# A change to a kernel

A Trainium2 kernel in raw Bass. Each change is traced through the code before it is run; then its result is given, and at the end why.

## The inputs

From the reference program:

~~~python
kernel_name = 'mk_audio_tower_d1_tok_audfeat256_r4_011a84'
~~~

The reference program's inputs, by name, type and shape:

~~~text
x: float32 [8, 375, 64]
L0_tok_l_in_w: float32 [192, 64]
L0_tok_l_in_b: float32 [192]
L0_tok_l_out_w: float32 [64, 64]
L0_tok_l_out_b: float32 [64]
L0_tok_ln1_g: float32 [64]
L0_tok_ln1_b: float32 [64]
L0_tok_ff_w1: float32 [256, 64]
L0_tok_ff_b1: float32 [256]
L0_tok_ff_w2: float32 [64, 256]
L0_tok_ff_b2: float32 [64]
L0_tok_ln2_g: float32 [64]
L0_tok_ln2_b: float32 [64]
L0_tok_m_in_w: float32 [192, 64]
L0_tok_m_in_b: float32 [192]
L0_tok_m_out_w: float32 [64, 64]
L0_tok_m_out_b: float32 [64]
L0_attn_W_Q: float32 [64, 64]
L0_attn_W_K: float32 [64, 64]
L0_attn_W_V: float32 [64, 64]
L0_ffn_Wq_pk: float32 [64, 512]
L0_ffn_pk_keys: float32 [2, 64, 8, 32]
L0_ffn_Wq: float32 [64, 512]
L0_ffn_keys_table: float32 [32768, 64]
L0_ffn_values_table: float32 [32768, 64]
L0_ffn_Wo: float32 [512, 64]
~~~

## The kernel

This version passes the check below. Parts that the changes do not touch are left out, as marked.

~~~python
from contextlib import ExitStack
import concourse.bass as bass
from concourse import mybir
import numpy as np
ALU = mybir.AluOpType
ACT = mybir.ActivationFunctionType
AX = mybir.AxisListType
F32 = mybir.dt.float32
F16 = mybir.dt.float16
BF16 = mybir.dt.bfloat16
B, L, D = 8, 375, 64
NPAIR = B // 2
KSIZE = 32
LOUT = L - KSIZE + 1
NF = L // 2 + 1
S = NF + 1
XCH = 3
XROWS = L // XCH
H = 8
DH = D // H
QT = ((0, 95), (95, 94))
EPS = 1e-5
TT = ((0, 128), (128, 128), (256, 88))
NT = len(TT)
DFF = 4 * D
NKEY = 64
TOPK = 16
DKEY = 32
NCH = NKEY * NKEY // 128
NCAND = 100
NEG = -3.0e38
FAR = -30000.0
DELTA = 1.5e-6
CONST = {}
_at = 0
for _n, _w in (("dft", XCH * 2 * NF), ("pe", S), ("eye", 128), ("mean", 128), ("head", H), ("rot", 128),
               ("cos", LOUT), ("sin", LOUT), ("decay", LOUT), ("causal", 128), ("sel", 2 * 8 * 128)):
    CONST[_n] = (_at, _at + _w)
    _at += _w
NCONST = _at
WT = {}
_at = 0
for _n, _w in (("q1", 128), ("k1", 128), ("v1", 128), ("o1", 128), ("q2", 128), ("k2", 128), ("v2", 128),
               ("o2", 128), ("f1", DFF), ("f2", 2 * D), ("rq", 128), ("rk", 128), ("rv", 128)):
    WT[_n] = (_at, _at + _w)
    _at += _w
NWT = _at
BIAS = {n: i for i, n in enumerate(("bq1", "bk1", "bv1", "bo1", "g1", "b1", "fb1a", "fb1b", "fb2", "g2", "b2",
                                    "bq2", "bk2", "bv2", "bo2"))}
NBIAS = len(BIAS)
def audio_tower(nc, consts, xrows, xcols, weights, biases, pkw, wq, wo, tables, out):
    with ExitStack() as ctx:
        def sb(name, shape, dt=F32):
            return ctx.enter_context(nc.sbuf_tensor(name, shape, dt))
        ps = ctx.enter_context(nc.psum_tensor("ps", [128, 8, 512], F32))
# ... lines 56 to 61 left out
        def const(name):
            return cst[:, CONST[name][0]:CONST[name][1]]
        def weight(name):
            return wts[:, WT[name][0]:WT[name][1]]
        def bias(name):
            return bia[:, BIAS[name]:BIAS[name] + 1]
# ... lines 68 to 70 left out
def token_mixer(nc, ps, hT, const, weight, bias, epst, cst, wts, bia, consts, xrows, xcols, weights, biases):
    with ExitStack() as ctx:
        def sb(name, shape, dt=F32):
            return ctx.enter_context(nc.sbuf_tensor(name, shape, dt))
        def sem(name):
            return ctx.enter_context(nc.semaphore(name))
# ... lines 77 to 88 left out
        P = sb("P", [95, 2, 4, S])
        Z = sb("Z", [95, 2, 4])
        rz = sb("rz", [95, 2, 4])
        PT = sb("PT", [95, 2, 2, 4 * 95])
# ... lines 93 to 128 left out
        ahead = (score_done, on_ready, oT_ready, pt_ready, ptr_done, rz_ready, exp_done, ot_mm)
        two = [slice(0, 2), slice(2, 4)]
        def bank2(b, width=S):
            return ps[:, b, 0:2 * width].rearrange("p (a s) -> p a s", a=2)
        with nc.Block() as block:
            @block.sync
            def _(sp_):
                for count in ahead:
                    sp_.sem_inc(count, 1)
                sp_.dma_start(xr[:, :, :].rearrange("p c n -> p (c n)"), xrows.rearrange("p c b d -> p (c b d)")).then_inc(s_x, 16)
                sp_.dma_start(cst[:, :], consts).then_inc(s_const, 16)
                sp_.dma_start(xT[:, :, :], xcols).then_inc(s_x, 16)
            @block.gpsimd
            def _(pool):
                pool.wait_ge(s_x, 32)
                nc.gpsimd.tensor_copy(src[:, :, 0:1], xT[:, :, L - 1:L]).then_inc(last_done, 1)
                pool.wait_ge(k_ready, 2)
                with pool.Fori(0, NPAIR) as p:
                    pool.wait_ge(score_done, 8 * p + 1)
                    nc.gpsimd.tensor_copy(kp[:, :], kT[:, bass.ds(p, 1), :].rearrange("p a s -> p (a s)")).then_inc(kp_ready, 1)
            @block.tensor
            def _(pe):
                def layer_norm(k, x, ready, n_ready, n):
                    for g in range(2):
                        pe.wait_ge(ready, n_ready + g)
                        nc.tensor.matmul(ps[:, g, 0:2 * S], const("mean"), x[:, two[g], :], start=True, stop=True).then_inc(mean_mm, 1)
                    for g in range(2):
                        pe.wait_ge(sqr_done, 2 * k + g + 1)
                        nc.tensor.matmul(ps[:, 2 + g, 0:2 * S], const("mean"), sqr[:, two[g], :], start=True, stop=True).then_inc(var_mm, 1)
# ... lines 158 to 178 left out
                with pe.Fori(0, NPAIR) as p:
                    def scores(t):
                        qt, b2, hf = t // 4, (t // 2) % 2, t % 2
                        q0, n = QT[qt]
                        rows = slice(64 * b2, 64 * b2 + 64)
                        for j in range(4):
                            mm = nc.tensor.matmul(ps[0:n, 2 * hf + j // 2, (j % 2) * S:(j % 2 + 1) * S],
                                                  qz[rows, 4 * hf + j, q0:q0 + n], kp[rows, :],
                                                  start=True, stop=True)
                        mm.then_inc(score_done, 1)
                    def values(t):
                        qt, b2, hf = t // 4, (t // 2) % 2, t % 2
                        n = QT[qt][1]
                        pe.wait_ge(pt_ready, 8 * p + t + 2)
                        pe.wait_ge(on_ready, 8 * p + max(t - 1, 0) + 1)
                        if t in (1, 5):
                            pe.wait_ge(oT_ready, 2 * p + t // 4 + 1)
# ... lines 196 to 278 left out
            def _(act):
                def deviations(k):
                    for g in range(2):
                        act.wait_ge(cen_done, 2 * k + g + 1)
                        nc.scalar.activation(sqr[:, two[g], :], cen[:, two[g], :], ACT.Square).then_inc(sqr_done, 1)
                    for g in range(2):
                        act.wait_ge(var_mm, 2 * k + g + 1)
                        nc.scalar.activation(rstd[:, two[g], :], bank2(2 + g), ACT.Sqrt, bias=epst[:, :]).then_inc(std_done, 1)
# ... lines 287 to 299 left out
                with act.Fori(0, NPAIR) as p:
                    for t in range(8):
                        qt, b2, hf = t // 4, (t // 2) % 2, t % 2
                        n = QT[qt][1]
                        act.wait_ge(ebias_done, 8 * p + t + 1)
                        act.wait_ge(ptr_done, 8 * p + max(t - 1, 0) + 1)
                        act.wait_ge(rz_ready, 8 * p + max(t - 1, 0) + 1)
                        for j in range(4):
                            a = nc.scalar.activation(P[0:n, hf, j, :], ps[0:n, 2 * hf + j // 2, (j % 2) * S:(j % 2 + 1) * S],
# ... lines 309 to 338 left out
            def _(dve):
                V = nc.vector
                def layer_norm(k, gain, shift):
                    for g in range(2):
                        dve.wait_ge(mean_mm, 2 * k + g + 1)
                        V.tensor_tensor(cen[:, two[g], :], x1[:, two[g], :], bank2(g), ALU.subtract).then_inc(cen_done, 1)
                    for g in range(2):
                        dve.wait_ge(std_done, 2 * k + g + 1)
                        V.reciprocal(rstd[:, two[g], :], rstd[:, two[g], :]).then_inc(rstd_done, 1)
                        dve.wait_ge(rstd_done, 2 * k + g + 1)
                        V.scalar_tensor_tensor(sqr[:, two[g], :], cen[:, two[g], :], gain, rstd[:, two[g], :], ALU.mult, ALU.mult).then_inc(norm_done, 1)
                        dve.wait_ge(norm_done, 2 * k + g + 1)
                        V.tensor_scalar(x1[:, two[g], :], sqr[:, two[g], :], shift, None, ALU.add).then_inc(ln_done, 1)
# ... lines 352 to 365 left out
                with dve.Fori(0, NPAIR) as p:
# ... lines 367 to 369 left out
                    def normalise(t):
                        qt, b2, hf = t // 4, (t // 2) % 2, t % 2
                        n = QT[qt][1]
                        dve.wait_ge(pv_done, 8 * p + t + 1)
                        if t % 4 == 0:
                            dve.wait_ge(ot_mm, 2 * p + t // 4 + 1)
                        V.tensor_tensor(On[0:n, 64 * b2 + 32 * hf:64 * b2 + 32 * hf + 32].rearrange("p (h d) -> p h d", h=4),
                                        ps[0:n, 6 + hf, 0:32].rearrange("p (h d) -> p h d", h=4),
                                        rz[0:n, hf, :, None].to_broadcast([n, 4, DH]), ALU.mult).then_inc(on_ready, 1)
                    def spread(t):
                        n = QT[t // 4][1]
                        hf = t % 2
                        dve.wait_ge(exp_done, 8 * p + t + 2)
                        V.reciprocal(rz[0:n, hf, :], Z[0:n, hf, :]).then_inc(rz_ready, 1)
                        dve.wait_ge(ptr_done, 8 * p + t + 2)
                        V.tensor_copy(PT[:, hf, :, :], ps[0:95, 4:6, 0:380]).then_inc(pt_ready, 1)
                    for t in range(8):
# ... lines 387 to 391 left out
                        dve.wait_ge(max_done, 8 * p + t + 1)
                        dve.wait_ge(exp_done, 8 * p + max(t - 1, 0) + 1)
                        V.tensor_scalar(ebias[0:n, hf, :], negmax[0:n, hf, :], DH ** -0.5, None, ALU.mult).then_inc(ebias_done, 1)
                        if t >= 2:
# ... lines 396 to 418 left out
                dve.wait_ge(om_done, 1)
                V.tensor_reduce(m2[:, :], s2[:, :, :], AX.X, ALU.max).then_inc(soft2, 1)
                dve.wait_ge(soft2, 1)
                V.tensor_tensor(s2[:, :, :], s2[:, :, :], m2[:, :, None].to_broadcast([H, B, S]), ALU.subtract).then_inc(soft2, 1)
# ... lines 423 to 442 left out
                dve.wait_ge(plus_done, 1)
                V.tensor_scalar(sp[:, 1, :], sp[:, 0, :], 0.0, None, ALU.max).then_inc(plus_done, 1)
                dve.wait_ge(plus_done, 2)
                V.scalar_tensor_tensor(sp[:, 2, :], sp[:, 1, :], 2.0, sp[:, 0, :], ALU.mult, ALU.subtract).then_inc(plus_done, 1)
                dve.wait_ge(plus_done, 5)
                V.tensor_tensor(sp[:, 5, :], sp[:, 4, :], sp[:, 1, :], ALU.add).then_inc(plus_done, 1)
                dve.wait_ge(plus_done, 6)
                V.tensor_scalar(sp[:, 6, :], sp[:, 5, :], 0.1, 0.01, ALU.mult, ALU.max).then_inc(plus_done, 1)
                dve.wait_ge(plus_done, 7)
                V.tensor_scalar(tau[:, 0, :], sp[:, 6, :], 1.0, None, ALU.min).then_inc(tau_step, 1)
# ... lines 453 to 475 left out
def retention(nc, ps, hT, x2T, epst, const, weight):
    with ExitStack() as ctx:
        def sb(name, shape, dt=F32):
            return ctx.enter_context(nc.sbuf_tensor(name, shape, dt))
        def sem(name):
            return ctx.enter_context(nc.semaphore(name))
# ... lines 482 to 495 left out
        def flat(a):
            return a.rearrange("p a s -> p (a s)")
        with nc.Block() as block:
            @block.tensor
            def _(pe):
                def layer_norm(k, ready, first):
                    for p in range(NPAIR):
                        if ready is not None:
                            pe.wait_ge(ready, first + 2 * p)
                        nc.tensor.matmul(ps[:, p, 0:LOUT], const("mean"), hT[:, p, :], start=True, stop=True).then_inc(mean_mm, 1)
                    for p in range(NPAIR):
                        pe.wait_ge(sqr_done, NPAIR * k + p + 1)
                        nc.tensor.matmul(ps[:, 4 + p, 0:LOUT], const("mean"), sqr[:, p, :], start=True, stop=True).then_inc(var_mm, 1)
# ... lines 509 to 527 left out
                def scores(b):
                    p, rows = b // 2, slice(64 * (b % 2), 64 * (b % 2) + 64)
                    pe.wait_ge(rot_ready, NPAIR + p + 1)
                    if b == 0:
                        pe.wait_ge(v_ready, NT)
                        pe.wait_ge(sin_done, 2 * NPAIR)
                    if b >= 2:
                        pe.wait_ge(dec_ready, NT * (b - 1))
                    for t, (t0, n) in enumerate(TT):
                        nc.tensor.matmul(ps[0:n, 3 * (b % 2) + t, 0:LOUT - t0], rqk[rows, 1, p, t0:t0 + n],
                                         rqk[rows, 0, p, t0:LOUT], start=True, stop=True).then_inc(score_mm, 1)
                def mix(b):
                    p, b2 = b // 2, b % 2
                    pe.wait_ge(dec_ready, NT * (b + 1))
                    if b >= 2:
                        pe.wait_ge(ret_done, b - 1)
                    for t, (t0, n) in enumerate(TT):
                        mm = nc.tensor.matmul(ps[64 * b2:64 * b2 + 64, 6 + b2, t0:LOUT],
                                              rv[0:n, t, 128 * p + 64 * b2:128 * p + 64 * b2 + 64],
                                              dec[0:n, b2, t, 0:LOUT - t0], start=(t == 0), stop=(t == NT - 1))
                    mm.then_inc(ret_mm, 1)
# ... lines 549 to 556 left out
                def deviations(k):
                    for p in range(NPAIR):
                        act.wait_ge(cen_done, NPAIR * k + p + 1)
                        nc.scalar.activation(sqr[:, p, :], cen[:, p, :], ACT.Square).then_inc(sqr_done, 1)
                    for p in range(NPAIR):
                        act.wait_ge(var_mm, NPAIR * k + p + 1)
                        nc.scalar.activation(rstd[:, p, :], ps[:, 4 + p, 0:LOUT], ACT.Sqrt, bias=epst[:, :]).then_inc(std_done, 1)
# ... lines 564 to 573 left out
            def _(pool):
                for w in range(2):
                    for p in range(NPAIR):
                        pool.wait_ge(raw_ready, NPAIR * w + p + 1)
                        if w == 1:
                            pool.wait_ge(rot_ready, p + 1)
                        nc.gpsimd.tensor_tensor(rcos[:, p, :], raw[:, w, p, :], const("cos"), ALU.mult).then_inc(cos_done, 1)
            @block.vector
            def _(dve):
                V = nc.vector
                def layer_norm(k):
                    for p in range(NPAIR):
                        dve.wait_ge(mean_mm, NPAIR * k + p + 1)
                        V.tensor_tensor(cen[:, p, :], hT[:, p, :], ps[:, p, 0:LOUT], ALU.subtract).then_inc(cen_done, 1)
                    for p in range(NPAIR):
                        dve.wait_ge(std_done, NPAIR * k + p + 1)
                        V.reciprocal(rstd[:, p, :], rstd[:, p, :]).then_inc(rstd_done, 1)
                        dve.wait_ge(rstd_done, NPAIR * k + p + 1)
                        V.tensor_tensor(x2T[:, p, :], cen[:, p, :], rstd[:, p, :], ALU.mult).then_inc(ln_done, 1)
# ... lines 593 to 600 left out
                def decay(b):
                    for t, (t0, n) in enumerate(TT):
                        dve.wait_ge(score_mm, NT * b + t + 1)
                        if b >= 2:
                            dve.wait_ge(ret_mm, b - 1)
                        V.tensor_tensor(dec[0:n, b % 2, t, 0:LOUT - t0], ps[0:n, 3 * (b % 2) + t, 0:LOUT - t0],
                                        const("decay")[0:n, 0:LOUT - t0], ALU.mult).then_inc(dec_ready, 1)
                def add(b):
                    rows = slice(64 * (b % 2), 64 * (b % 2) + 64)
                    dve.wait_ge(ret_mm, b + 1)
                    V.tensor_tensor(hT[rows, b // 2, :], hT[rows, b // 2, :], ps[rows, 6 + b % 2, 0:LOUT], ALU.add).then_inc(ret_done, 1)
# ... lines 612 to 617 left out
def product_key_attention(nc, ps, hT, x2T, const, pkw, wq, wo, tables, out):
    with ExitStack() as ctx:
        def sb(name, shape, dt=F32):
            return ctx.enter_context(nc.sbuf_tensor("k_" + name, shape, dt))
        def sem(name):
            return ctx.enter_context(nc.semaphore("k_" + name))
        NDC = NCH // 2
        WINDOW = (0, 2, 3, 1)
# ... lines 626 to 648 left out
        aS = sb("aS", [128, NT, 2, 2, 32])
        spl = sb("spl", [128, NT, 5, 2, 32], F16)
        X = sb("X", [128, 2, 4, LOUT], F16)
        E = sb("E", [128, 2, 2, LOUT])
        W = sb("W", [128, 4, 2, LOUT])
# ... lines 654 to 657 left out
        P = sb("P", [128, NT, LOUT])
# ... lines 659 to 661 left out
        PT = sb("PT", [128, NT, LOUT])
# ... lines 663 to 670 left out
        a_step, low_step, high_ready, low_ready, x_mm, x_ready = (
            sem("a_step"), sem("low_step"), sem("high_ready"), sem("low_ready"), sem("x_mm"), sem("x_ready"))
        log_mm, e_done, w_done, main_done = sem("log_mm"), sem("e_done"), sem("w_done"), sem("main_done")
        kvs_ready, kvt_mm, kv_ready, kt_mm, kT_ready, q_mm, qT_ready = (
            sem("kvs_ready"), sem("kvt_mm"), sem("kv_ready"), sem("kt_mm"), sem("kT_ready"), sem("q_mm"), sem("qT_ready"))
# ... lines 676 to 679 left out
        AHEAD = {q_mm: 1, gain_ready: 1, main_done: 4, kvs_ready: 1, y_done: 1}
        def ahead(s):
            return AHEAD[s]
        def wait_alone(eng, s, value):
            eng.wait_ge(s, value)
            eng.sem_inc(passed, 1)
        def rounds(eng, body):
            with eng.Fori(0, H // 2) as hh:
                for slot in range(2):
                    body.head(hh, slot)
                    with eng.Fori(0, NPAIR) as pair:
                        for par in range(2):
                            g = hh * 8 + pair + 4 * slot
                            i = hh * 16 + pair * 2 + (8 * slot + par)
                            body.item(i, slot, par, g, pair)
        with nc.Block() as block:
            @block.sync
            def _(sync):
                def load(slot, head):
                    if isinstance(head, int):
                        t, q = tables[head], wq[:, head, :]
                        sync.dma_start(tab[:, slot, :, :], t).then_inc(s_tab[slot], 16)
                        sync.dma_start(wqh[:, slot, :], q).then_inc(s_tab[slot], 16)
                    else:
                        sync.dma_start(tab[:, slot, :, :], tables[bass.ds(head, 1)].rearrange("a p c d -> p (a c) d")).then_inc(s_tab[slot], 16)
                        sync.dma_start(wqh[:, slot, :], wq[:, bass.ds(head, 1), :].rearrange("p a d -> p (a d)")).then_inc(s_tab[slot], 16)
                for s, n in AHEAD.items():
                    sync.sem_inc(s, n)
# ... lines 708 to 711 left out
                with sync.Fori(0, H // 2 - 1) as hh:
                    for slot in range(2):
                        wait_alone(sync, main_done, hh * (16 * NDC) + (8 * NDC * (slot + 1) + ahead(main_done)))
                        wait_alone(sync, q_mm, hh * 16 + (8 * (slot + 1) + ahead(q_mm)))
                        load(slot, hh * 2 + (slot + 2))
            @block.tensor
            def _(pe):
                mm_, tr_ = nc.tensor.matmul, nc.tensor.transpose
                eye = const("eye")
                def similarities(n, par, head):
                    pe.wait_ge(xs_ready, n + 1)
                    for t, (t0, m) in enumerate(TT):
                        rhs = (wf[:, head, :, :] if isinstance(head, int) else wf[:, bass.ds(head, 1), :, :].rearrange("p a b k -> p (a b) k"))
                        mm = mm_(ps[0:m, MID0, 128 * t:128 * t + 128], xs[:, par, t0:t0 + m], rhs, start=True, stop=True)
                    mm.then_inc(sim_mm, 1)
                def turn_scores(n, r):
                    if r == 0:
                        pe.wait_ge(low_ready, n + 1)
                    else:
                        pe.wait_ge(x_ready, 2 * n + 1)
                    bank = ps[:, MID0, :].bitcast(F16)
                    for k in range(2):
                        for t, (t0, m) in enumerate(TT):
                            mm = tr_(bank[:, LOUT * k + t0:LOUT * k + t0 + m],
                                     spl[0:m, t, 2 * r + k:2 * r + k + 2, :, :].rearrange("p b x j -> p (b x j)"), eye16[0:m, 0:m])
                    mm.then_inc(x_mm, 1)
                def log_weights(i, par, d):
                    for k in range(2):
                        c = 2 * d + k
                        mm = mm_(ps[:, 2 * (d % 2) + k, 0:LOUT], sel[:, (c // 8) % 2, c % 8, :], X[:, par, c // 8, :], start=True, stop=True)
                    mm.then_inc(log_mm, 1)
                def table_sum(i, slot, par, d):
                    pe.wait_ge(w_done, i * NDC + (d + 1))
                    for k in range(2):
                        c = 2 * d + k
                        mm = mm_(ps[:, 4 + par, 0:LOUT], tab[:, slot, 8 * WINDOW[c // 8] + c % 8, :], W[:, d % 4, k, :], start=(c == 0), stop=(c == NCH - 1))
                    mm.then_inc(main_done, 1)
                def turn_kv(i):
                    pe.wait_ge(y_done, i + ahead(y_done))
                    pe.wait_ge(kvs_ready, i + (1 + ahead(kvs_ready)))
                    for t, (t0, m) in enumerate(TT):
                        mm = tr_(ps[0:m, MID1, 128 * t:128 * t + 128], kvs[:, t0:t0 + m], eye)
                    mm.then_inc(kvt_mm, 1)
                def turn_keys(i):
                    wait_alone(pe, kv_ready, i + 1)
                    for t, (t0, m) in enumerate(TT):
                        mm = tr_(ps[0:64, MID1, t0:t0 + m], kv[0:m, t, 0:64], eye[0:m, 0:m])
                    mm.then_inc(kt_mm, 1)
                def queries(i, slot, par):
                    wait_alone(pe, kT_ready, i + 1)
                    mm_(ps[0:64, MID1, 0:LOUT], wqh[:, slot, :], xs[:, par, :], start=True, stop=True).then_inc(q_mm, 1)
                def attention_scores(i, pj, last=False):
                    if last:
                        wait_alone(pe, kT_ready, i + 1)
                    else:
                        pe.wait_ge(sim_ready, i + 2)
                        pe.wait_ge(qT_ready, i + 1)
                    for t, (t0, m) in enumerate(TT):
                        keys = t0 + m
                        bank, c0 = ((MID0, 0), (MID0, 128), (MID1, 0))[t]
                        mm_(ps[0:m, bank, c0:c0 + keys], qT[:, pj, t0:t0 + m], kT[:, 0:keys], start=True, stop=False)
                        mm = mm_(ps[0:m, bank, c0 + t0:c0 + keys], eyeb[0:m, 0:m], causb[0:m, 0:m], start=False, stop=True)
                    mm.then_inc(s_mm, 1)
                def turn_probabilities(i):
                    pe.wait_ge(pn_ready, i + 1)
                    for kt, (k0, kn) in enumerate(TT):
                        bank, c0 = ((MID1, 0), (MID0, 0), (MID1, LOUT))[kt]
                        for t, (t0, m) in enumerate(TT):
                            if t >= kt:
                                mm = tr_(ps[0:kn, bank, c0 + t0 - k0:c0 + t0 - k0 + m], P[0:m, t, k0:k0 + kn], eye[0:m, 0:m])
                    mm.then_inc(pt_mm, 1)
                def attention_output(i):
                    pe.wait_ge(pt_ready, i + 1)
                    pe.wait_ge(pt1_ready, i + 1)
                    for kt, (k0, kn) in enumerate(TT):
                        mm = mm_(ps[0:64, MID1, k0:LOUT], kv[0:kn, kt, 64:128], PT[0:kn, kt, 0:LOUT - k0], start=(kt == 0), stop=(kt == NT - 1))
                    mm.then_inc(o_mm, 1)
                def project(i, head):
                    wait_alone(pe, oT_ready, i + 1)
                    rhs = wos[:, head, :] if isinstance(head, int) else wos[:, bass.ds(head, 1), :].rearrange("p a d -> p (a d)")
                    for t, (t0, m) in enumerate(TT):
                        mm = mm_(ps[0:m, MID1, 64 * t:64 * t + 64], oT[:, t0:t0 + m], rhs, start=True, stop=True)
                    mm.then_inc(y_mm, 1)
# ... lines 795 to 809 left out
                pe.wait_ge(y_ready0, NT)
                pe.wait_ge(x_ready, 2)
                log_weights(0, 0, 0)
                log_weights(0, 0, 1)
                class Body:
                    @staticmethod
                    def head(hh, slot):
                        wait_alone(pe, s_tab[slot], hh * 32 + 32)
                    @staticmethod
                    def item(i, slot, par, g, pair):
                        nj = 1 - par
                        pe.wait_ge(kvs_ready, i + ahead(kvs_ready))
                        for d in range(NDC):
                            table_sum(i, slot, par, d)
                            if d + 2 < NDC:
                                log_weights(i, par, d + 2)
                            else:
                                if d == NDC - 2:
                                    pe.wait_ge(x_ready, i * 2 + 3)
                                log_weights(i + 1, nj, d + 2 - NDC)
                            if d == 0:
                                turn_kv(i)
                            if d == 1:
                                similarities(i + 1, nj, (g + par) // 4 if par else g // 4)
                            if d == 2:
                                turn_keys(i)
                            if d == 3:
                                queries(i, slot, par)
                            if d == 5:
                                if par == 0:
                                    pe.wait_ge(x_ready, i * 2 + 2)
                                attention_scores(i, nj)
                            if d == 8:
                                turn_probabilities(i)
                            if d == 10:
                                attention_output(i)
                            if d == 12:
                                turn_scores(i + 1, 0)
                            if d == 13:
                                project(i, g // 4 if par else ((g + 31) // 4) % 8)
                            if d == 14:
                                turn_scores(i + 1, 1)
                rounds(pe, Body)
                n = H * B
                turn_kv(n)
                turn_keys(n)
                attention_scores(n, 1, last=True)
                turn_probabilities(n)
                attention_output(n)
                project(n, H - 1)
            @block.scalar
            def _(act):
                A = nc.scalar.activation
                def copy_similarities(n):
                    act.wait_ge(sim_mm, n + 1)
                    A(sS[:, 0:2, :, :], ps[:, MID0, 0:256], ACT.Copy)
                    A(sS[0:88, 2, :, :], ps[0:88, MID0, 256:384], ACT.Copy).then_inc(sim_ready, 1)
                def candidate_weights(n):
                    act.wait_ge(thr_ready, n * 6 + 6)
                    A(ecs[:, :, :], rc[:, :, :], ACT.Exp)
                    A(small[:, 4, :], small[:, 3, :], ACT.Exp).then_inc(ecs_ready, 1)
                def high_part(n):
                    act.wait_ge(a_step, n * 3 + 3)
                    A(spl[:, :, 0:4, 0, :], aS[:, :, :, :, :].rearrange("p t u a j -> p t (u a) j"), ACT.Copy).then_inc(high_ready, 1)
                def copy_turned(n, par, r):
                    act.wait_ge(x_mm, n * 2 + (r + 1))
                    A(X[:, par, 2 * r:2 * r + 2, :], ps[:, MID0, :].bitcast(F16)[:, 0:2 * LOUT], ACT.Copy).then_inc(x_ready, 1)
                def exponentials(i, d):
                    act.wait_ge(log_mm, i * NDC + (d + 1))
                    A(E[:, d % 2, :, :], ps[:, 2 * (d % 2):2 * (d % 2) + 2, 0:LOUT], ACT.Exp).then_inc(e_done, 1)
                def take_sums(i, pj):
                    act.wait_ge(main_done, i * NDC + ahead(main_done))
                    A(kvs[:, :], ps[:, 4 + pj, 0:LOUT], ACT.Copy).then_inc(kvs_ready, 1)
                def scale_kv(i, pj):
                    act.wait_ge(gain_ready, i + ahead(gain_ready))
                    act.wait_ge(kvt_mm, i + 1)
                    for t, (t0, m) in enumerate(TT):
                        a = A(kv[0:m, t, :], ps[0:m, MID1, 128 * t:128 * t + 128], ACT.Copy, scale=gain[0:m, pj, t:t + 1])
                    a.then_inc(kv_ready, 1)
                def copy_keys(i):
                    act.wait_ge(kt_mm, i + 1)
                    A(kT[:, :], ps[0:64, MID1, 0:LOUT], ACT.Copy).then_inc(kT_ready, 1)
                def copy_queries(i, par):
                    act.wait_ge(q_mm, i + (1 + ahead(q_mm)))
                    A(qT[:, par, :], ps[0:64, MID1, 0:LOUT], ACT.Copy, scale=D ** -0.5).then_inc(qT_ready, 1)
                def probabilities(i):
                    act.wait_ge(nmax_done, i * 3 + 3)
                    for t, (t0, m) in enumerate(TT):
                        bank, c0 = ((MID0, 0), (MID0, 128), (MID1, 0))[t]
                        a = A(P[0:m, t, 0:t0 + m], ps[0:m, bank, c0:c0 + t0 + m], ACT.Exp, bias=nmax[0:m, t:t + 1],
                              accum_out=zz[0:m, t:t + 1])
                    a.then_inc(p_done, 1)
                def copy_turned_probabilities(i):
                    act.wait_ge(pt_mm, i + 1)
                    A(PT[:, 0, :], ps[:, MID1, 0:LOUT], ACT.Copy)
                    A(PT[0:88, 2, 0:88], ps[0:88, MID1, LOUT:LOUT + 88], ACT.Copy).then_inc(pt_ready, 1)
                def copy_output(i):
                    act.wait_ge(o_mm, i + 1)
                    A(oT[:, :], ps[0:64, MID1, 0:LOUT], ACT.Copy).then_inc(oT_ready, 1)
# ... lines 909 to 920 left out
                class Body:
                    @staticmethod
                    def head(hh, slot):
                        pass
                    @staticmethod
                    def item(i, slot, par, g, pair):
                        nj = 1 - par
                        for d in range(NDC):
                            exponentials(i, d)
                            if d == 0:
                                take_sums(i, nj)
                            if d == 1:
                                scale_kv(i, nj)
                            if d == 2:
                                copy_similarities(i + 1)
                            if d == 3:
                                copy_keys(i)
                            if d == 4:
                                copy_queries(i, par)
                            if d == 7:
                                probabilities(i)
                            if d == 9:
                                copy_turned_probabilities(i)
                            if d == 10:
                                candidate_weights(i + 1)
                            if d == 11:
                                high_part(i + 1)
                                copy_output(i)
                            if d == 13:
                                copy_turned(i + 1, nj, 0)
                            if d == 15:
                                copy_turned(i + 1, nj, 1)
                rounds(act, Body)
                n = H * B
                take_sums(n, 1)
                scale_kv(n, 1)
                copy_keys(n)
                probabilities(n)
                copy_turned_probabilities(n)
                copy_output(n)
                act.wait_ge(y_done, n + 1 + ahead(y_done))
                for t, (t0, m) in enumerate(TT):
                    act.dma_start(out[:, t0:t0 + m, :].rearrange("b t d -> t b d"), y[0:m, :, t, :]).then_inc(s_out, 16)
                act.wait_ge(s_out, 16 * NT)
            @block.gpsimd
            def _(pool):
                G = nc.gpsimd
                def centre_scores(n):
                    pool.wait_ge(thr_ready, n * 6 + 6)
                    for a in range(2):
                        G.tensor_tensor(aS[:, :, :, a, :], sS[:, :, a, :].rearrange("p t (u j) -> p t u j", u=2),
                                        off[:, :, a, None, None].to_broadcast([128, NT, 2, 32]), ALU.subtract).then_inc(a_step, 1)
                    wait_alone(pool, a_step, n * 3 + 2)
                    G.tensor_scalar(aS[:, :, :, :, :], aS[:, :, :, :, :], FAR, None, ALU.max).then_inc(a_step, 1)
                    pool.wait_ge(high_ready, n + 1)
                    G.tensor_tensor(spl[:, :, 0:4, 1, :], aS[:, :, :, :, :].rearrange("p t u a j -> p t (u a) j"),
                                    spl[:, :, 0:4, 0, :], ALU.subtract).then_inc(low_step, 1)
                    wait_alone(pool, low_step, n + 1)
                    G.tensor_copy(spl[:, :, 4, :, :], spl[:, :, 0, :, :]).then_inc(low_ready, 1)
                def normalise(i):
                    wait_alone(pool, rz_ready, i + 1)
                    for t, (t0, m) in enumerate(TT):
                        a = G.tensor_scalar(P[0:m, t, 0:t0 + m], P[0:m, t, 0:t0 + m], rz[0:m, t:t + 1], None, ALU.mult)
                    a.then_inc(pn_ready, 1)
                pool.wait_ge(zeroed, 6)
                centre_scores(0)
                class Body:
                    @staticmethod
                    def head(hh, slot):
                        pass
                    @staticmethod
                    def item(i, slot, par, g, pair):
                        normalise(i)
                        centre_scores(i + 1)
# ... lines 995 to 997 left out
            def _(dve):
                V = nc.vector
                MX, AM, LOW, DT, EDT = 0, 1, 2, 3, 4
                def take_tokens(par, pair):
                    s = x2T[64 * par:64 * par + 64, pair, :] if isinstance(pair, int) else \
                        x2T[64 * par:64 * par + 64, bass.ds(pair, 1), :].rearrange("p a s -> p (a s)")
                    V.tensor_copy(xs[:, par, :], s).then_inc(xs_ready, 1)
                STEPS = 6 + 6 + 6 + 2 + 3 + 3 + 3
                def halves_max(n, second):
                    if second:
                        wait_alone(dve, top_step, n * STEPS + 12)
                    else:
                        wait_alone(dve, sim_ready, n + 1)
                    for t, (t0, m) in enumerate(TT):
                        for p in range(2):
                            o = top[0:m, t, p, 8:16] if second else top[0:m, t, p, 0:8]
                            V.max(o, (rp if second else sS)[0:m, t, p, :]).then_inc(top_step, 1)
                def halves_drop(n):
                    wait_alone(dve, top_step, n * STEPS + 6)
                    for t, (t0, m) in enumerate(TT):
                        for p in range(2):
                            V.match_replace(rp[0:m, t, p, :], top[0:m, t, p, 0:8], sS[0:m, t, p, :], NEG).then_inc(top_step, 1)
                def candidates(n):
                    dve.wait_ge(top_step, n * STEPS + 18)
                    for r, c, lo, hi, k in ((0, 0, 0, 4, 16), (1, 64, 4, 16, 3)):
                        V.tensor_tensor(cand[:, :, c:c + (hi - lo) * k].rearrange("p t (a b) -> p t a b", b=k),
                                        top[:, :, 1, lo:hi, None].to_broadcast([128, NT, hi - lo, k]),
                                        top[:, :, 0, None, 0:k].to_broadcast([128, NT, hi - lo, k]), ALU.add).then_inc(top_step, 1)
                def sums_max(n, second):
                    wait_alone(dve, top_step, n * STEPS + (26 if second else 20))
                    for t in range(NT):
                        o = fin[:, t, 8:16] if second else fin[:, t, 0:8]
                        V.max(o, (rc if second else cand)[:, t, :]).then_inc(top_step, 1)
                def sums_drop(n):
                    wait_alone(dve, top_step, n * STEPS + 23)
                    for t in range(NT):
                        V.match_replace(rc[:, t, :], fin[:, t, 0:8], cand[:, t, :], NEG).then_inc(top_step, 1)
                def threshold(n):
                    dve.wait_ge(top_step, n * STEPS + STEPS)
                    mx = fin[:, :, 0]
                    V.tensor_reduce(small[:, AM, :], top[:, :, :, :].rearrange("p t a k -> p t (a k)"), AX.X, ALU.max,
                                    apply_absolute_value=True).then_inc(thr_ready, 1)
                    V.tensor_tensor(rc[:, :, :], cand[:, :, :], fin[:, :, 0:1].to_broadcast([128, NT, NCAND]), ALU.subtract).then_inc(thr_ready, 1)
                    dve.wait_ge(thr_ready, n * 6 + 1)
                    V.scalar_tensor_tensor(small[:, LOW, :], small[:, AM, :], -DELTA, fin[:, :, 15], ALU.mult, ALU.add).then_inc(thr_ready, 1)
                    dve.wait_ge(thr_ready, n * 6 + 3)
                    V.scalar_tensor_tensor(small[:, MX, :], mx, -80.0, small[:, LOW, :], ALU.add, ALU.max).then_inc(thr_ready, 1)
                    dve.wait_ge(thr_ready, n * 6 + 4)
                    V.tensor_tensor(small[:, DT, :], small[:, MX, :], mx, ALU.subtract)
                    V.tensor_copy(off[:, :, 1], top[:, :, 1, 0]).then_inc(thr_ready, 1)
                    V.tensor_tensor(off[:, :, 0], small[:, MX, :], top[:, :, 1, 0], ALU.subtract).then_inc(thr_ready, 1)
                def softmax_sum(n):
                    dve.wait_ge(ecs_ready, n + 1)
                    for t in range(NT):
                        V.scalar_tensor_tensor(ecs[:, t, :], cand[:, t, :], small[:, MX, t:t + 1], ecs[:, t, :], ALU.is_ge, ALU.mult,
                                               accum_out=zs[:, t:t + 1]).then_inc(z_done, 1)
                def token_gain(n, par):
                    dve.wait_ge(z_done, n * 3 + 3)
                    V.reciprocal(zs[:, :], zs[:, :]).then_inc(rz_z, 1)
                    dve.wait_ge(rz_z, n + 1)
                    V.tensor_tensor(gain[:, par, :], small[:, EDT, :], zs[:, :], ALU.mult).then_inc(gain_ready, 1)
                def weights(i, d):
                    dve.wait_ge(main_done, i * NDC + (d - 3 + ahead(main_done)))
                    dve.wait_ge(e_done, i * NDC + (d + 1))
                    V.scalar_tensor_tensor(W[:, d % 4, :, :], ps[:, 2 * (d % 2):2 * (d % 2) + 2, 0:LOUT], 0.0, E[:, d % 2, :, :],
                                           ALU.is_ge, ALU.mult).then_inc(w_done, 1)
                def row_max(i):
                    dve.wait_ge(s_mm, i + 1)
                    for t, (t0, m) in enumerate(TT):
                        bank, c0 = ((MID0, 0), (MID0, 128), (MID1, 0))[t]
                        V.tensor_reduce(nmax[0:m, t:t + 1], ps[0:m, bank, c0:c0 + t0 + m], AX.X, ALU.max, negate=True).then_inc(nmax_done, 1)
                def row_sum(i):
                    dve.wait_ge(p_done, i + 1)
                    V.reciprocal(rz[:, :], zz[:, :]).then_inc(rz_ready, 1)
                def copy_turned_probabilities(i):
                    dve.wait_ge(pt_mm, i + 1)
                    V.tensor_copy(PT[:, 1, 0:216], ps[:, MID0, 0:216]).then_inc(pt1_ready, 1)
                def add_output(i, b):
                    dve.wait_ge(y_mm, i + 1)
                    if isinstance(b, int):
                        full, part = y[:, b, 0:2, :], y[0:88, b, 2, :]
                    else:
                        full = y[:, bass.ds(b, 1), 0:2, :].rearrange("p a t d -> p (a t) d")
                        part = y[0:88, bass.ds(b, 1), 2, :].rearrange("p a d -> p (a d)")
                    V.tensor_tensor(full, full, ps[:, MID1, 0:128].rearrange("p (t d) -> p t d", t=2), ALU.add)
                    V.tensor_tensor(part, part, ps[0:88, MID1, 128:192], ALU.add).then_inc(y_done, 1)
                def cast(o, name):
                    V.tensor_copy(o, const(name)).then_inc(cast_done, 1)
                cast(sel[:, :, :, :].rearrange("p w c m -> p (w c m)"), "sel")
                cast(eye16[:, :], "eye")
                cast(eyeb[:, :], "eye")
                cast(causb[:, :], "causal")
                V.memset(wf[:, H, :, :], 0.0).then_inc(wf_ready, 1)
                V.memset(ps[:, 5, :], 0.0).then_inc(zeroed, 1)
                V.memset(qT[:, 1, :], 0.0).then_inc(zeroed, 1)
                V.memset(sS[:, 2, :, :], 0.0).then_inc(zeroed, 1)
                V.memset(top[:, 2, :, :], 0.0).then_inc(zeroed, 1)
                V.memset(gain[:, :, :], 0.0).then_inc(zeroed, 1)
                V.memset(zz[:, :], 1.0).then_inc(zeroed, 1)
                dve.wait_ge(zeroed, 6)
                take_tokens(0, 0)
                halves_max(0, False)
                halves_drop(0)
                halves_max(0, True)
                candidates(0)
                sums_max(0, False)
                sums_drop(0)
                sums_max(0, True)
                threshold(0)
                softmax_sum(0)
                token_gain(0, 0)
                class Body:
                    @staticmethod
                    def head(hh, slot):
                        pass
                    @staticmethod
                    def item(i, slot, par, g, pair):
                        nj = 1 - par
                        for d in range(NDC):
                            weights(i, d)
                            if d == 0:
                                dve.wait_ge(q_mm, i + ahead(q_mm))
                                take_tokens(nj, (pair + 1) % 4 if par else pair)
                            if d == 3:
                                halves_max(i + 1, False)
                            if d == 4:
                                halves_drop(i + 1)
                            if d == 5:
                                halves_max(i + 1, True)
                            if d == 6:
                                row_max(i)
                                candidates(i + 1)
                            if d == 7:
                                sums_max(i + 1, False)
                            if d == 8:
                                row_sum(i)
                                sums_drop(i + 1)
                            if d == 9:
                                sums_max(i + 1, True)
                                copy_turned_probabilities(i)
                            if d == 10:
                                threshold(i + 1)
                            if d == 12:
                                softmax_sum(i + 1)
                            if d == 13:
                                token_gain(i + 1, nj)
                            if d == 14:
                                add_output(i, pair * 2 if par else ((pair + 3) % 4) * 2 + 1)
                rounds(dve, Body)
                n = H * B
                row_max(n)
                row_sum(n)
                copy_turned_probabilities(n)
                add_output(n, B - 1)
def _constants():
    c = np.zeros((128, NCONST), np.float32)
    def put(name, a):
        lo, hi = CONST[name]
        a = np.asarray(a, np.float64 if a.dtype == np.float64 else np.float32)
        c[:a.shape[0], lo:hi] = a.reshape(a.shape[0], -1)
# ... lines 1158 to 1176 left out
    put("cos", np.tile(np.cos(angles), (2, 1)))
    put("sin", np.tile(np.sin(angles), (2, 1)))
# ... lines 1179 to 1190 left out
def _pair(w):
    z = np.zeros((128, 128), w.dtype)
    z[:64, :64] = w
    z[64:, 64:] = w
    return z
def _twice(w):
    return np.concatenate([w, w], 0)
# ... lines 1198 to 1229 left out
def kernel(**inputs):
    import concourse.bacc as _bacc
    from concourse.bass_utils import run_bass_kernel_spmd as _run
    nc = _bacc.Bacc("TRN2", target_bir_lowering=False, num_devices=1)
    arrays, args = {}, {}
    for name, a in _arrays(inputs).items():
        arrays[f"in_{name}"] = a
        args[name] = nc.dram_tensor(f"in_{name}", a.shape, mybir.dt.from_np(a.dtype), kind="ExternalInput").ap()
    args["out"] = nc.dram_tensor("out_0", (B, LOUT, D), F32, kind="ExternalOutput").ap()
    audio_tower(nc, **args)
    r = _run(nc, [arrays], core_ids=[0])
    return r.results[0]["out_0"]
~~~

## The check

Each version is built for the chip and then run in the instruction-level simulator with its race detector on. The run must end, and the outputs must be finite and agree with the reference within bounds. A version can fail by a data race, a semaphore race, a deadlock, NaN or inf, wrong values, a read of memory that it has not written, or a refusal by the build. The simulator fills memory that was never written with NaN and refuses most reads of bytes that still belong to an earlier tile.

## Change 1, to the kernel above

~~~diff
--- before.py
+++ after.py
@@ -30,7 +30,7 @@
 NCAND = 100
 NEG = -3.0e38
 FAR = -30000.0
-DELTA = 1.5e-6
+DELTA = 5e-7
 CONST = {}
 _at = 0
 for _n, _w in (("dft", XCH * 2 * NF), ("pe", S), ("eye", 128), ("mean", 128), ("head", H), ("rot", 128),
@@ -741,7 +741,6 @@
                         mm = mm_(ps[:, 2 * (d % 2) + k, 0:LOUT], sel[:, (c // 8) % 2, c % 8, :], X[:, par, c // 8, :], start=True, stop=True)
                     mm.then_inc(log_mm, 1)
                 def table_sum(i, slot, par, d):
-                    pe.wait_ge(w_done, i * NDC + (d + 1))
                     for k in range(2):
                         c = 2 * d + k
                         mm = mm_(ps[:, 4 + par, 0:LOUT], tab[:, slot, 8 * WINDOW[c // 8] + c % 8, :], W[:, d % 4, k, :], start=(c == 0), stop=(c == NCH - 1))
@@ -820,35 +819,34 @@
                         nj = 1 - par
                         pe.wait_ge(kvs_ready, i + ahead(kvs_ready))
                         for d in range(NDC):
-                            table_sum(i, slot, par, d)
+                            pe.wait_ge(w_done, i * NDC + (d + 1))
                             if d + 2 < NDC:
                                 log_weights(i, par, d + 2)
                             else:
                                 if d == NDC - 2:
-                                    pe.wait_ge(x_ready, i * 2 + 3)
+                                    pe.wait_ge(x_ready, i * 2 + 4)
                                 log_weights(i + 1, nj, d + 2 - NDC)
+                            table_sum(i, slot, par, d)
                             if d == 0:
+                                similarities(i + 1, nj, (g + par) // 4 if par else g // 4)
+                            if d == 1:
                                 turn_kv(i)
-                            if d == 1:
-                                similarities(i + 1, nj, (g + par) // 4 if par else g // 4)
-                            if d == 2:
+                            if d == 3:
                                 turn_keys(i)
-                            if d == 3:
+                            if d == 4:
                                 queries(i, slot, par)
-                            if d == 5:
-                                if par == 0:
-                                    pe.wait_ge(x_ready, i * 2 + 2)
+                            if d == 6:
                                 attention_scores(i, nj)
-                            if d == 8:
+                            if d == 9:
                                 turn_probabilities(i)
                             if d == 10:
+                                turn_scores(i + 1, 0)
+                            if d == 11:
                                 attention_output(i)
                             if d == 12:
-                                turn_scores(i + 1, 0)
+                                turn_scores(i + 1, 1)
                             if d == 13:
                                 project(i, g // 4 if par else ((g + 31) // 4) % 8)
-                            if d == 14:
-                                turn_scores(i + 1, 1)
                 rounds(pe, Body)
                 n = H * B
                 turn_kv(n)
@@ -930,25 +928,25 @@
                             if d == 0:
                                 take_sums(i, nj)
                             if d == 1:
+                                copy_similarities(i + 1)
+                            if d == 2:
                                 scale_kv(i, nj)
-                            if d == 2:
-                                copy_similarities(i + 1)
-                            if d == 3:
+                            if d == 4:
                                 copy_keys(i)
-                            if d == 4:
+                            if d == 5:
                                 copy_queries(i, par)
-                            if d == 7:
+                            if d == 8:
+                                candidate_weights(i + 1)
                                 probabilities(i)
                             if d == 9:
+                                high_part(i + 1)
+                            if d == 10:
                                 copy_turned_probabilities(i)
-                            if d == 10:
-                                candidate_weights(i + 1)
                             if d == 11:
-                                high_part(i + 1)
+                                copy_turned(i + 1, nj, 0)
+                            if d == 12:
                                 copy_output(i)
                             if d == 13:
-                                copy_turned(i + 1, nj, 0)
-                            if d == 15:
                                 copy_turned(i + 1, nj, 1)
                 rounds(act, Body)
                 n = H * B
@@ -971,7 +969,7 @@
                         G.tensor_tensor(aS[:, :, :, a, :], sS[:, :, a, :].rearrange("p t (u j) -> p t u j", u=2),
                                         off[:, :, a, None, None].to_broadcast([128, NT, 2, 32]), ALU.subtract).then_inc(a_step, 1)
                     wait_alone(pool, a_step, n * 3 + 2)
-                    G.tensor_scalar(aS[:, :, :, :, :], aS[:, :, :, :, :], FAR, None, ALU.max).then_inc(a_step, 1)
+                    G.tensor_scalar(aS[:, :, :, :, :], aS[:, :, :, :, :], -NEG, FAR, ALU.min, ALU.max).then_inc(a_step, 1)
                     pool.wait_ge(high_ready, n + 1)
                     G.tensor_tensor(spl[:, :, 0:4, 1, :], aS[:, :, :, :, :].rearrange("p t u a j -> p t (u a) j"),
                                     spl[:, :, 0:4, 0, :], ALU.subtract).then_inc(low_step, 1)
@@ -1096,6 +1094,7 @@
                 V.memset(zz[:, :], 1.0).then_inc(zeroed, 1)
                 dve.wait_ge(zeroed, 6)
                 take_tokens(0, 0)
+                take_tokens(1, 0)
                 halves_max(0, False)
                 halves_drop(0)
                 halves_max(0, True)
@@ -1115,32 +1114,32 @@
                         nj = 1 - par
                         for d in range(NDC):
                             weights(i, d)
-                            if d == 0:
-                                dve.wait_ge(q_mm, i + ahead(q_mm))
-                                take_tokens(nj, (pair + 1) % 4 if par else pair)
+                            if d == 2:
+                                halves_max(i + 1, False)
                             if d == 3:
-                                halves_max(i + 1, False)
+                                halves_drop(i + 1)
                             if d == 4:
-                                halves_drop(i + 1)
+                                halves_max(i + 1, True)
                             if d == 5:
-                                halves_max(i + 1, True)
+                                candidates(i + 1)
+                                sums_max(i + 1, False)
                             if d == 6:
+                                sums_drop(i + 1)
+                                sums_max(i + 1, True)
+                            if d == 7:
+                                threshold(i + 1)
+                            if d == 8:
                                 row_max(i)
-                                candidates(i + 1)
-                            if d == 7:
-                                sums_max(i + 1, False)
-                            if d == 8:
+                            if d == 9:
                                 row_sum(i)
-                                sums_drop(i + 1)
-                            if d == 9:
-                                sums_max(i + 1, True)
+                            if d == 10:
                                 copy_turned_probabilities(i)
-                            if d == 10:
-                                threshold(i + 1)
+                            if d == 11:
+                                softmax_sum(i + 1)
                             if d == 12:
-                                softmax_sum(i + 1)
-                            if d == 13:
                                 token_gain(i + 1, nj)
+                                dve.wait_ge(q_mm, i + 1 + ahead(q_mm))
+                                take_tokens(par, (pair + 1) % 4)
                             if d == 14:
                                 add_output(i, pair * 2 if par else ((pair + 3) % 4) * 2 + 1)
                 rounds(dve, Body)
~~~

### Trace

1. The hunks, in order.
 - `DELTA` goes from 1.5e-6 to 5e-7 and is used in `threshold` on `small[:, LOW, :]`.
 - `table_sum` loses its `w_done` wait.
 - The PE body puts that wait at the head of each `d`, moves `log_weights` before `table_sum`, raises the `x_ready` wait from `i * 2 + 3` to `i * 2 + 4`, drops the `par == 0` wait on `x_ready`, and shifts the users of banks MID0 and MID1: similarities to 0, turn_kv 1, turn_keys 3, queries 4, attention_scores 6, turn_probabilities 9, turn_scores r0 10, attention_output 11, turn_scores r1 12.
 - The ACT body is shifted to match.
 - The GpSimd `tensor_scalar` on `aS` gets `-NEG, FAR, ALU.min, ALU.max`.
 - DVE takes tokens for item 1 at start-up.
 - The DVE body moves the top-k steps earlier and takes tokens at d=12 for item i+2.

2. Moved `w_done` wait. `pe.wait_ge(w_done, i * NDC + (d + 1))` still precedes both `log_weights(d+2)` and `table_sum(d)`. For i=0, d=0 it is 1, met by `weights(0, 0)`, which itself waited `e_done` 1. So both readers of banks 0 and 1 are done before `log_weights(0, 0, 2)` rewrites them. W slots: `weights(i, d)` waits `main_done` 16i+d+1, and with 4 ahead that is table_sum d-4 complete. Both closed by those lines.

3. `x_ready`. Round r of n brings the count to 2n+1+r. At d=14 of item i, 2i+4 means both rounds for i+1. ACT supplies it from `copy_turned(i + 1, nj, 1)` at its d=13, which needs x_mm from PE d=12. That is earlier in PE order, so no cycle. The removed wait for 2i+2 is now made by item i-1 at d=14, and for i=0 by `pe.wait_ge(x_ready, 2)`.

4. Tokens. `xs_ready` is 2 after start-up, and item i adds token i+2. `similarities(i + 1)` waits i+2: for i=0, 2; for i=5, 7, and items 0 to 4 plus start-up give 7; for i=63, 65, given 2+63=65. The slot is right: item i of parity `par` loads `(pair + 1) % 4` of the same parity. The overwrite of `xs[:, par]` waits `q_mm` i+2, which is `queries(i)` at PE d=4 complete, with `similarities(i)` before it in PE order. Nothing open here.

5. MID0 at d=0. `similarities(i + 1)` overwrites what `copy_turned(i, ., 1)` read. The wait for `x_ready` 2i+2 in the previous item (or start-up) orders it. At d=6 `attention_scores` overwrites the similarities after `sim_ready` i+2, given by ACT at d=1. Good.

6. MID1. turn_kv waits `y_done` i+1 (add_output i-1) and `kvs_ready` i+2. turn_keys waits `kv_ready`; queries waits `kT_ready`; attention_scores waits `qT_ready` i+1, the copy of `queries(i)`. turn_probabilities waits `pn_ready`, which follows `p_done`. attention_output waits `pt_ready`; project waits `oT_ready`. Each handover of MID1 has its wait.

7. Deadlock between the shifted bodies? ACT d=8: `candidate_weights(i + 1)` needs DVE `threshold` at d=7; `probabilities` needs `row_max` at DVE d=8, which needs `s_mm` from PE d=6. ACT d=9: `high_part` needs Pool's `a_step`, behind `normalise(i)`, which needs `row_sum` at DVE d=9, which needs `p_done` from ACT d=8; `weights(i, 9)` needs exponential 9, issued before `high_part`. PE d=10 needs `low_ready`; ACT d=11 needs PE d=10; PE d=11 needs ACT and DVE d=10; PE d=12 needs ACT d=11; PE d=13 needs ACT d=12. The chain only goes forward.

8. SBUF reuse. `sS` is rewritten at ACT d=1: Pool's reads for i ended before `high_part(i)` passed its `a_step` wait, and DVE's before `thr_ready`. `off` is rewritten at DVE d=7, after `weights(i, 0)`, whose `e_done` follows `high_part(i)` on ACT. `gain[:, nj]` at d=12 is later than `scale_kv` on ACT at d=2, through `ecs_ready`. `sums_max` directly after `candidates` still waits `top_step` 20 alone. These hold.

9. Pool operands. -NEG is 3.0e38, finite in fp32; two immediates over SBUF fp32 data; the result is clipped as before for ordinary values. The smaller `DELTA` only narrows the tie margin; no wrong value follows from the printed lines.

10. MID0 between d=9 and d=10. `turn_probabilities(i)` writes its kt=1 block to `ps[.., MID0, 0:216]`. DVE reads it: `V.tensor_copy(PT[:, 1, 0:216], ps[:, MID0, 0:216]).then_inc(pt1_ready, 1)`, at DVE d=10. The next PE writer of MID0 is now `turn_scores(i + 1, 0)` at PE d=10, through `ps[:, MID0, :].bitcast(F16)`, fp16 columns 0 to 687, which is words 0 to 343. These overlap words 0 to 215. Does PE wait for `pt1_ready` first? The only wait for it is in `attention_output`, `pe.wait_ge(pt1_ready, i + 1)`. That was at d=10, ahead of turn_scores at d=12. It is now at d=11, behind turn_scores.

11. Could another wait order them? For i=0: PE at d=10 waits `w_done` 11, from `weights(0, 10)`, which DVE issues before the copy at the same d. turn_scores waits `low_ready` 2, whose chain is Pool's `centre_scores(1)`, `thr_ready` 12 (DVE d=7), `high_ready` 2 (ACT d=9), and `rz_ready` 1 (DVE d=9). Every link lies before the DVE copy. `pt_mm` orders the copy after turn_probabilities only. So the copy and turn_scores(1, 0) have no path between them.

12. Timing may separate them often, since Pool's chain after `normalise` is long; that is not an order. The Trainium skill's PSUM page says a TensorE write and a VectorE read in one bank and quadrant at once raise a collision, and the hardware does not arbitrate. MID0's number is in an unprinted line, but both accesses use the same name. ACT's copy at d=10 reads MID1, so it is not involved.

13. Weighing. Tokens, counters and MID1 close and no cycle exists. The single fault is the lost `pt1_ready` order before turn_scores round 0 rewrites MID0, present from item 0 and in every item after it. A race detector should be expected to report a PE write against a DVE read of MID0. The remaining doubt is whether it reports a pair that the simulated timing keeps apart.

Verdict before the run: it fails with a data race (chance of passing: 10 in 100).

### Result

The version failed with a data race.

~~~text
PsumBankConflict: PSUM bank conflict (core 0): PE WRITE(ps) and the earlier DVE READ(ps) both use PSUM bank 6, partitions 0-31, and nothing orders them: the earlier instruction is DVE instruction #428 and engine PE is only synchronized with DVE instructions through #427.
Prior Instruction I-3506 : DVE TensorCopy wait:S[k_ppt_mm]>=R[DVE_tmp_3393] out=[dt.float32@k_PT_set+344:[[1032, 128], [1, 216]]] in=[dt.float32@ps_set+3072:[[4096, 128], [1, 216]]]  update:S[k_pt1_ready]++1
Current Instruction I-1820 :  PE Matmult wait:S[k_low_ready]>=R[PE_tmp_1703] out=[dt.float16@ps_set+6144:[[8192, 128], [1, 128]]] in=[dt.float16@k_eye16_set:[[128, 128], [1, 128]], dt.float16@k_spl_set:[[960, 128], [1, 128]]] start_tensor_calc=True stop_tensor_calc=True is_transpose=True tile_size=(128, 128) tile_position=(0, 0) 
~~~

## Trying a fix

Step 10 names this fault: DVE #428 is the `PT[:, 1, 0:216]` copy, and the PE Matmult waiting on `k_low_ready` is `turn_scores(i + 1, 0)`. Bank 6 is MID0. PE must wait for `pt1_ready` i+1 first; waiting in the body keeps the new order.

~~~diff
--- before.py
+++ after.py
@@ -841,4 +841,5 @@
                                 turn_probabilities(i)
                             if d == 10:
+                                pe.wait_ge(pt1_ready, i + 1)
                                 turn_scores(i + 1, 0)
                             if d == 11:
~~~

The copy for item i brings `pt1_ready` to i+1, so PE now rewrites MID0 after it. That copy needs only `pt_mm` from PE d=9 and `weights(i, 10)`, whose log weights PE issued at d=8, so no cycle forms. The other handovers of banks 6 and 7 keep their waits. What remains is a slip hidden by the early stop, or the smaller `DELTA` letting a tied candidate drop out. Chance of passing: 87 in 100.

The patched version passed the check.

The run confirms that the wait supplies the missing order and that the check finds no second fault behind it; the patched version was not run on a chip. The patch cures the fault and keeps the new order of the blocks. The message gives bank 6 for MID0; the forecast's bank 7 for MID1 rests on an unprinted line, and is likely because the printed lines use banks 0 to 5 for other work. The smaller `DELTA` was not tested alone.

## Why change 1 failed

The Trainium skill's PSUM page decides the case: TensorE writing while VectorE reads the same bank and quadrant collides, and nothing arbitrates. Before the change `attention_output` at d=10 stood ahead of `turn_scores` at d=12, so PE's in-order stream carried its wait. On a chip the run could go wrong, by a collision or by a copy of overwritten data; how often the timing would let them meet was not measured.

The trace in hindsight. The verdict before the run was right. Step 10 decided it by asking which wait on `pt1_ready` PE meets before MID0 is rewritten, and step 11 by following each other wait back to a DVE instruction ahead of the copy. Both hold.

Step 12 left MID0's number open as unprinted; the message gives bank 6. Step 13's doubt, whether the detector reports a pair that timing may separate, is settled: it reports missing order. Step 13's single fault is borne out as far as the check reaches, since the patched version, with one wait added, passed. Which trip raised the message is not printed; item 0 is likely.

To carry over. When one engine's work is reordered around memory that another engine also uses, list each wait that a moved block carries, and check that every access that relied on that wait still comes after it or is ordered by another path. In PSUM this covers any two engines' accesses to one bank and quadrant.
